# A change to a kernel

A Trainium2 kernel in Tile for eight cores. Each change is traced through the code before it is run; then its result is given, and at the end why.

## The inputs

From the reference program:

~~~python
kernel_name = 'mk_prb_d1_jaxref_r2_17cfbd'
~~~

The reference program's inputs, by name, type and shape, before any split over the cores:

~~~text
L0_attn_x: bfloat16 [4, 2048, 512]
L0_attn_wq: bfloat16 [512, 512]
L0_attn_wk: bfloat16 [512, 512]
L0_attn_wv: bfloat16 [512, 512]
L0_attn_wo: bfloat16 [512, 512]
L0_ffn_Wq: bfloat16 [512, 512]
L0_ffn_bq: bfloat16 [512]
L0_ffn_Wk: bfloat16 [512, 512]
L0_ffn_bk: bfloat16 [512]
L0_ffn_Wv: bfloat16 [512, 512]
L0_ffn_bv: bfloat16 [512]
L0_ffn_Wp: bfloat16 [512, 512]
L0_ffn_bp: bfloat16 [512]
L0_ffn_Wr: bfloat16 [15, 512]
L0_ffn_br: bfloat16 [15]
L0_ffn_Ws: bfloat16 [2, 512]
L0_ffn_bs: bfloat16 [2]
L0_ffn_temperature: bfloat16 [16, 1, 1]
L0_ffn_query_embedding: bfloat16 [16, 1, 32]
~~~

## The kernel

This version passes the check below.

~~~python
import contextlib
import math
from collections import deque
import numpy as np
import concourse.bass as bass
import concourse.tile as tile
from concourse import mybir
from concourse.replica_groups import get_cc_xor_peer_info
F32 = mybir.dt.float32
BF = mybir.dt.bfloat16
AF = mybir.ActivationFunctionType
OP = mybir.AluOpType
AX = mybir.AxisListType
D = 512
HD = 32
NH = 8
HC = NH * HD
T = 2048
NT = T // 128
CH = ("core_a", "core_b")
EPS_ATT = 1e-6
EPS_LN = 1e-5
KB = 1024
def BC(ap, axis, n):
    shape = list(ap.shape)
    shape[axis] = n
    return ap.broadcast_to(shape)
def input_shard_spec():
    spec = {"L0_attn_x": (CH, None, None)}
    for k in ("wq", "wk", "wv"):
        spec["L0_attn_" + k] = (None, "hbm")
    for k in ("Wq", "Wk", "Wv"):
        spec["L0_ffn_" + k] = ("hbm", None)
    for k in ("bq", "bv"):
        spec["L0_ffn_" + k] = ("hbm",)
    for k in ("temperature", "query_embedding"):
        spec["L0_ffn_" + k] = ("hbm", None, None)
    return spec
def kernel(tc, ins, outs):
    nc = tc.nc
    out = outs[0]
    x = ins["L0_attn_x"]
    groups = [list(range(8))]
    pe, dve, act, pool, sp = nc.tensor, nc.vector, nc.scalar, nc.gpsimd, nc.sync
    with contextlib.ExitStack() as es:
        def sb(name, bufs=1):
            return es.enter_context(tc.sbuf_pool(name=name, bufs=bufs))
        const, big, ov = sb("const"), sb("big"), sb("ov")
        wk1, wk2, wk3 = sb("wk1", 1), sb("wk2", 2), sb("wk3", 3)
        pqr, pqn, pp = sb("pqr", 3), sb("pqn", 2), sb("pp", 4)
        pl, pat, pst = sb("pl", 4), sb("pat", 10), sb("pst", 12)
        ps_s = es.enter_context(tc.psum_pool(name="ps_s", bufs=2))
        ps_a = es.enter_context(tc.psum_pool(name="ps_a", bufs=1))
        ps_o = es.enter_context(tc.psum_pool(name="ps_o", bufs=1))
        es.enter_context(tc.manual_schedule())
        def rowb(src, n):
            return BC(src.rearrange("(o n) -> o n", o=1), 0, 128)
        def ctile(shape, dt, name):
            return const.tile(shape, dt, name=name)
        xq = [ov.tile([128, 4, D], BF, name=f"xq{i}", offset=4 * i * KB) for i in range(4)]
        tmpb = ctile([128, NH], BF, "tmpb")
        qe = ctile([NH, HD], BF, "qe")
        bqb, bvb, bpb = ctile([128, HC], BF, "bqb"), ctile([128, HC], BF, "bvb"), ctile([128, D], BF, "bpb")
        b17 = ctile([128, 17], BF, "b17")
        wrs = ctile([17, D], BF, "wrs")
        wl = {k: big.tile([128, 4, HC], BF, name="l" + k) for k in ("wq", "wk", "wv")}
        wo = big.tile([128, 4, D], BF, name="wo")
        WT = {k: big.tile([128, 4, HC], BF, name="t" + k) for k in ("Wq", "Wk", "Wv")}
        WpT = big.tile([128, 4, D], BF, name="WpT")
        for t in range(4):
            sp.dma_start(out=xq[0][:, t, :], in_=x[0, t * 128:(t + 1) * 128, :])
        def load_x(i):
            sp.dma_start(out=xq[i][:], in_=x[0, i * 512:(i + 1) * 512, :].rearrange("(t p) n -> p t n", p=128))
        for k in ("Wq", "Wk", "Wv"):
            sp.dma_start_transpose(out=WT[k][:], in_=ins["L0_ffn_" + k][:, :])
            if k == "Wk":
                load_x(1)
        act.dma_start(out=tmpb[:], in_=rowb(ins["L0_ffn_temperature"][:, 0, 0], NH))
        act.dma_start(out=qe[:], in_=ins["L0_ffn_query_embedding"][:, 0, :])
        act.dma_start(out=bqb[:], in_=rowb(ins["L0_ffn_bq"][:], HC))
        act.dma_start(out=bvb[:], in_=rowb(ins["L0_ffn_bv"][:], HC))
        load_x(2)
        load_x(3)
        pid = sp.partition_id()
        hf = pid % 2
        halves = (hf * HC, HC - hf * HC)
        for k in ("wv", "wk", "wq"):
            sp.dma_start(out=wl[k][:], in_=ins["L0_attn_" + k].rearrange("(c p) n -> p c n", p=128))
        for j, o in enumerate(halves):
            sp.dma_start_transpose(out=WpT[:, 2 * j:2 * j + 2, :], in_=ins["L0_ffn_Wp"][:, bass.ds(o, HC)])
        def late_loads():
            sp.dma_start(out=bpb[:], in_=rowb(ins["L0_ffn_bp"][:], D))
            sp.dma_start(out=b17[:, 0:2], in_=rowb(ins["L0_ffn_bs"][:], 2))
            sp.dma_start(out=b17[:, 2:17], in_=rowb(ins["L0_ffn_br"][:], 15))
            for j, o in enumerate(halves):
                sp.dma_start(out=wo[:, 2 * j:2 * j + 2, :],
                             in_=ins["L0_attn_wo"][bass.ds(o, HC), :].rearrange("(c p) n -> p c n", p=128))
                sp.dma_start(out=wrs[0:2, j * HC:(j + 1) * HC], in_=ins["L0_ffn_Ws"][:, bass.ds(o, HC)])
                sp.dma_start(out=wrs[2:17, j * HC:(j + 1) * HC], in_=ins["L0_ffn_Wr"][:, bass.ds(o, HC)])
        xts = {t: xq[t // 4][:, t % 4, :] for t in range(NT)}
        xw = ctile([128, 512], BF, "xw")
        dve.memset(xw[:], 0.0)
        epsb = ctile([128, 2], F32, "epsb")
        dve.memset(epsb[:, 0:1], EPS_LN)
        dve.memset(epsb[:, 1:2], 0.0)
        ident = ctile([128, 128], BF, "ident")
        pool.memset(ident[:], 1.0)
        pool.affine_select(out=ident[:], in_=ident[:], pattern=[[-1, 128]], base=0, channel_multiplier=1,
                           compare_op=OP.is_equal, fill=0.0)
        mhalf = ctile([128, 16], F32, "mhalf")
        pool.memset(mhalf[:], -0.5)
        spr = ctile([128, NH], F32, "spr")
        qer = ctile([128, NH], F32, "qer")
        qesp = ctile([128, 2], F32, "qesp")
        spa, spe = ctile([128, NH], F32, "spa"), ctile([128, NH], F32, "spe")
        pool.tensor_scalar(out=spa[:], in0=tmpb[:], scalar1=0.0, scalar2=2.0, op0=OP.min, op1=OP.mult)
        pool.tensor_tensor(out=spa[:], in0=spa[:], in1=tmpb[:], op=OP.subtract)
        act.activation(out=spe[:], in_=spa[:], func=AF.Exp)
        pool.tensor_scalar(out=spe[:], in0=spe[:], scalar1=1.0, scalar2=None, op0=OP.add)
        act.activation(out=spe[:], in_=spe[:], func=AF.Ln)
        act.activation(out=spa[:, 0:1], in_=epsb[:, 1:2], func=AF.Sqrt)
        def softplus():
            pool.tensor_scalar(out=spr[:], in0=tmpb[:], scalar1=0.0, scalar2=None, op0=OP.max)
            pool.tensor_tensor(out=spr[:], in0=spr[:], in1=spe[:], op=OP.add)
            pool.tensor_scalar(out=spr[:], in0=spr[:], scalar1=1.0 / math.sqrt(HD), scalar2=None, op0=OP.mult)
        caus = ctile([128, 128], BF, "caus")
        bmask = ctile([128, 4, 33], BF, "bmask")
        V = big.tile([128, NT, NH, 33], BF, name="V")
        vl = [big.tile([128, 4, NH, 33], BF, name=f"vl{i}") for i in range(2)]
        def late_consts():
            pool.memset(V[:, :, :, 32:33], 1.0)
            for v in vl:
                pool.memset(v[:, :, :, 32:33], 1.0)
            pool.memset(caus[:], 1.0)
            pool.affine_select(out=caus[:], in_=caus[:], pattern=[[1, 128]], base=0, channel_multiplier=-1,
                               compare_op=OP.is_ge, fill=0.0)
            pool.memset(bmask[:], 0.0)
            for h in range(4):
                pool.memset(bmask[h * 32:(h + 1) * 32, h, :], 1.0)
        xnT = big.tile([128, NT, 4, 128], BF, name="xnT")
        hn = big.tile([128, 2, 8, HC], BF, name="hn")
        ln_o = big.tile([128, 2, 8, HC], BF, name="ln_o")
        rden = big.tile([128, NH, NT], F32, name="rden")
        KR = [big.tile([128, 4, 512], BF, name=f"KR{g}") for g in range(2)]
        wrsT = ctile([128, 4, 17], BF, "wrsT")
        mv, rst = ctile([128, NT, 2], F32, "mv"), ctile([128, NT], F32, "rst")
        head_mode, rot = [True], [0]
        def psum_o(shape, dt):
            if head_mode[0]:
                rot[0] = (rot[0] + 1) % 3
                if rot[0] < 2:
                    return ps_s.tile(shape, dt, name="S", tag="S")
            return ps_o.tile(shape, dt, name="O", tag="O")
        step = [-1]
        todo = {}
        def after(d, f):
            todo.setdefault(step[0] + d, []).append(f)
        def run_todo(upto):
            while True:
                ks = [k for k in todo if k <= upto]
                if not ks:
                    return
                for f in todo.pop(min(ks)):
                    f()
        def ln_stats(t):
            st = wk3.tile([128, 6], F32, name="bst")
            dve.bn_stats(out=st[:], in_=xts[t])
            dve.bn_aggr(out=mv[:, t, :], in_=st[:])
        def ln_rstd(t0, n):
            pool.tensor_scalar(out=rst[:, t0:t0 + n], in0=mv[:, t0:t0 + n, 1], scalar1=EPS_LN, scalar2=None, op0=OP.add)
            pool.tensor_tensor(out=rst[:, t0:t0 + n], in0=rst[:, t0:t0 + n], in1=mhalf[:, 0:n], op=OP.pow)
        nmr = ctile([128, NT], F32, "nmr")
        def ln_nmr(t0, n):
            pool.tensor_tensor(out=nmr[:, t0:t0 + n], in0=mv[:, t0:t0 + n, 0], in1=rst[:, t0:t0 + n], op=OP.mult)
            pool.tensor_scalar(out=nmr[:, t0:t0 + n], in0=nmr[:, t0:t0 + n], scalar1=-1.0, scalar2=None, op0=OP.mult)
        xn_n = [0]
        def xn_tile():
            xn_n[0] += 1
            return ov.tile([128, 2, D], BF, name="xn", offset=(16 + 2 * (xn_n[0] % 8)) * KB)
        def ln_norm(t, eng, xn):
            if eng is act:
                act.activation(out=xn, in_=xts[t], func=AF.Identity, scale=rst[:, t:t + 1], bias=nmr[:, t:t + 1])
            else:
                dve.tensor_scalar(out=xn, in0=xts[t], scalar1=mv[:, t, 0:1], scalar2=rst[:, t:t + 1],
                                  op0=OP.subtract, op1=OP.mult)
        def ln_pe(t, xns, eng):
            n = len(xns)
            p = psum_o([128, n, 4, 128], BF)
            for i, xn in enumerate(xns):
                for c in range(4):
                    pe.transpose(p[:, i, c, :], xn[:, c * 128:(c + 1) * 128], ident[:])
            if eng is act:
                act.copy(out=xnT[:, t:t + n, :, :], in_=p[:])
            else:
                dve.tensor_copy(out=xnT[:, t:t + n, :, :], in_=p[:])
        def ln_dma(t, n=2, eng=dve):
            xn = xn_tile()
            for i in range(n):
                ln_norm(t + i, eng, xn[:, i, :])
            sp.dma_start_transpose(out=xnT[:, t:t + n, :, :].rearrange("p t c s -> p (t c) s"),
                                   in_=xn[:].rearrange("p t f -> p (t f)"))
        def wrs_T():
            p = psum_o([128, 4, 18], BF)
            for c in range(4):
                pe.transpose(p[:, c, 0:17], wrs[:, c * 128:(c + 1) * 128], ident[0:17, 0:17])
            dve.tensor_copy(out=wrsT[:], in_=p[:, :, 0:17])
        def qe_T():
            p = psum_o([128, NH], BF)
            for r in range(4):
                pe.transpose(p[32 * r:32 * r + 32, :], qe[:], ident[0:NH, 0:NH])
            softplus()
            dve.tensor_tensor(out=qer[:], in0=p[:], in1=spr[:], op=OP.mult)
            for r in range(4):
                pool.tensor_copy(out=qesp[32 * r:32 * r + 32, :],
                                 in_=qer[32 * r:32 * r + 32, :].rearrange("p (g h) -> p g h", h=4)[:, :, r])
        def k_part(n):
            p = psum_o([128, 3, 128], F32)
            for h in range(3):
                for c in range(4):
                    for r in range(4):
                        pe.matmul(p[32 * r:32 * r + 32, h, :], lhsT=WT["Wk"][:, c, 32 * h:32 * h + 32],
                                  rhs=xnT[:, 4 * n + r, c, :],
                                  start=(c == 0), stop=(c == 3))
            dve.tensor_copy(out=KR[0][:, 0:3, n * 128:(n + 1) * 128], in_=p[:])
        def k_round(h):
            p = psum_o([128, 4, 128], F32)
            for c in range(4):
                for r in range(4):
                    pe.matmul(p[32 * r:32 * r + 32, :, :], lhsT=WT["Wk"][:, c, 32 * h:32 * h + 32],
                              rhs=xnT[:, :, c, :].rearrange("p (j r) s -> p r j s", r=4)[:, r],
                              start=(c == 0), stop=(c == 3))
            dve.tensor_copy(out=KR[h // 4][:, h % 4, :], in_=p[:].rearrange("p j s -> p (j s)"))
        ones1 = ctile([1, 128], BF, "ones1")
        dve.memset(ones1[:], 1.0)
        def v_round(n, j, eng=dve):
            p = psum_o([128, 2, NH, 32], F32)
            t0 = 4 * n + 2 * j
            for tt in range(2):
                for c in range(4):
                    pe.matmul(p[:, tt, :, :], lhsT=xnT[:, t0 + tt, c, :],
                              rhs=WT["Wv"][:, c, :], start=(c == 0), stop=(c == 3 and eng is dve))
                if eng is act:
                    pe.matmul(p[:, tt, :, :], lhsT=ones1[:], rhs=bvb[0:1, :], start=False, stop=True)
            if eng is act:
                act.copy(out=V[:, t0:t0 + 2, :, 0:32], in_=p[:])
                return
            dve.tensor_tensor(out=V[:, t0:t0 + 2, :, 0:32], in0=p[:],
                              in1=BC(bvb[:].rearrange("p (o h d) -> p o h d", o=1, d=32), 1, 2), op=OP.add)
        qn, QR = {}, {}
        def q_round(n, t0, nt, h0, nh, fast=False, between=None):
            w = nh * HD
            p = psum_o([128, nt, w], F32)
            for tt in range(nt):
                t = 4 * n + t0 + tt
                for c in range(4):
                    pe.matmul(p[:, tt, :], lhsT=xnT[:, t, c, :],
                              rhs=WT["Wq"][:, c, h0 * HD:h0 * HD + w], start=(c == 0), stop=(c == 3))
            qf = wk2.tile([128, nt, w], F32, name="qf")
            dve.tensor_tensor(out=qf[:], in0=p[:],
                              in1=BC(bqb[:, h0 * HD:h0 * HD + w].rearrange("p (o n) -> p o n", o=1), 1, nt), op=OP.add)
            sq = wk1.tile([128, nt * nh, HD], F32, name="sq")
            ss = wk2.tile([128, nt * nh], F32, name="ss")
            f = wk2.tile([128, nt, nh], F32, name="qfac")
            if n not in qn:
                qn[n] = pqn.tile([128, 4, HC], BF, name="qn")
            e = dve if fast else pool
            q3 = qf[:].rearrange("p t (h d) -> p (t h) d", d=HD)
            dve.tensor_tensor(out=sq[:], in0=q3, in1=q3, op=OP.mult)
            dve.tensor_reduce(out=ss[:], in_=sq[:], axis=AX.X, op=OP.add)
            if fast:
                act.activation(out=ss[:], in_=ss[:], func=AF.Sqrt, bias=epsb[:, 1:2])
                between()
                dve.reciprocal(out=ss[:], in_=ss[:])
            else:
                pool.tensor_tensor(out=ss[:], in0=ss[:], in1=mhalf[:, 0:nt * nh], op=OP.pow)
            e.tensor_tensor(out=f[:], in0=ss[:].rearrange("p (t h) -> p t h", t=nt),
                            in1=BC(spr[:, h0:h0 + nh].rearrange("p (o h) -> p o h", o=1), 1, nt), op=OP.mult)
            e.tensor_tensor(out=qn[n][:, t0:t0 + nt, h0 * HD:h0 * HD + w].rearrange("p t (h d) -> p t h d", d=HD),
                            in0=qf[:].rearrange("p t (h d) -> p t h d", d=HD),
                            in1=BC(f[:].rearrange("p t (h o) -> p t h o", o=1), 3, HD), op=OP.mult)
        def qr_round(h, eng=dve):
            p = psum_o([128, 4, 128], BF)
            for t in range(4):
                for r in range(4):
                    pe.transpose(p[32 * r:32 * r + 32, t, :], qn[0][:, t, 32 * h:32 * h + 32], ident[:])
            if (0, 0) not in QR:
                QR[0, 0] = pqr.tile([128, 4, 512], BF, name="QR")
            d = QR[0, 0][:, h, :].rearrange("p (t n) -> p t n", t=4)
            if eng is act:
                act.activation(out=d, in_=p[:], func=AF.Identity, bias=qer[:, h:h + 1])
            else:
                dve.tensor_scalar(out=d, in0=p[:], scalar1=qer[:, h:h + 1], scalar2=None, op0=OP.add)
        def qt_round(g, n):
            p = psum_o([128, 4, 128], BF)
            for t in range(4):
                pe.transpose(p[:, t, :], qn[n][:, t, g * 128:(g + 1) * 128], ident[:])
            qt = wk2.tile([128, 512], BF, name="QT")
            dve.tensor_scalar(out=qt[:].rearrange("p (t n) -> p t n", t=4), in0=p[:],
                              scalar1=qesp[:, g:g + 1], scalar2=None, op0=OP.add)
            QR[g, n] = pqr.tile([128, 4, 512], BF, name="QR")
            qd = nc.dram_tensor(f"qd{g}{n}", [128, 512], BF)
            sp.dma_start(out=qd[:, :], in_=qt[:])
            for r in range(4):
                sp.dma_start(out=QR[g, n][32 * r:32 * r + 32, :, :], in_=qd[:, :].rearrange("(h d) s -> d h s", h=4))
        banks, blocks = [], []
        def block(h, q0, ql, fin=None, acc_of=None, a0=0):
            blocks.append((h, q0, ql, fin, acc_of, a0))
            return len(blocks) - 1
        def key_tiles(ql, j0, j1):
            per = 512 // ql
            return [[4 * (j + i) + r for i in range(per)] for j in range(j0, j1, per) for r in range(4)]
        ids = [block(h, 0, 512, None, 0, 4 * h) for h in range(3)]
        for j in range(4):
            for h in range(3):
                for kts in key_tiles(512, j, j + 1):
                    banks.append((ids[h], kts, kts[0] == 0, kts[0] == 15))
        order = [(h, 0, 512) for h in range(3, NH)]
        for q0, ql in ((512, 512), (1024, 512), (1536, 256), (1792, 256)):
            order += [(h, q0, ql) for h in range(NH)]
        for (h, q0, ql) in order:
            bid = block(h, q0, ql, (q0 // 256, ql // 256) if h == NH - 1 else None)
            lst = key_tiles(ql, 0, 4)
            for i, kts in enumerate(lst):
                banks.append((bid, kts, i == 0, i == len(lst) - 1))
        steps = [banks[i:i + 3] for i in range(0, len(banks), 3)]
        ns = len(steps)
        first_use = {}
        for i, st in enumerate(steps):
            for (bid, *_) in st:
                first_use.setdefault((blocks[bid][0], blocks[bid][1] // 512), i)
        S, P = {}, {}
        acc = {}
        ajobs = {r: deque() for r in range(4)}
        AT, a_done, live = {}, {}, [0]
        def emit_qk(i):
            S[i] = ps_s.tile([128, 3, 512], F32, name="S", tag="S")
            rows = set()
            for s, (bid, kts, first, last) in enumerate(steps[i]):
                h, q0, ql = blocks[bid][:3]
                for m, kt in enumerate(kts):
                    r, j = kt % 4, kt // 4
                    rows.add(r)
                    pe.matmul(S[i][:, s, m * ql:(m + 1) * ql],
                              lhsT=KR[h // 4][32 * r:32 * r + 32, h % 4, j * 128:(j + 1) * 128],
                              rhs=QR[h // 4, q0 // 512][32 * r:32 * r + 32, h % 4, q0 % 512:q0 % 512 + ql], start=True, stop=True)
            if len(rows) == 3:
                r = ({0, 1, 2, 3} - rows).pop()
                if ajobs[r] and live[0] < 10 and (not crit or crit[0][0] > i):
                    return a_round(*ajobs[r].popleft())
            return None
        def a_round(h, n):
            g, r = h // 4, h % 4
            p = psum_o([128, 4, 128], F32)
            for c in range(4):
                pe.matmul(p[:, c, :], lhsT=lT["wk", g, n][32 * r:32 * r + 32, c * 128:(c + 1) * 128],
                          rhs=lT["wq", g, n][32 * r:32 * r + 32, c * 128:(c + 1) * 128], start=True, stop=True)
            live[0] += 1
            def evac():
                AT[h, n] = pat.tile([128, 4, 128], BF, name="AT")
                dve.tensor_tensor(out=AT[h, n][:], in0=p[:], in1=BC(caus[:].rearrange("p (o t) -> p o t", o=1), 1, 4),
                                  op=OP.mult)
                a_done[n] = a_done.get(n, 0) + 1
            return evac
        def emit_exp(i):
            n = len(steps[i])
            P[i] = pp.tile([128, 3, 512], BF, name="P")
            act.activation(out=P[i][:, 0:n, :], in_=S[i][:, 0:n, :], func=AF.Exp)
        fin_q = []
        def pv_parts(i):
            lst = list(enumerate(steps[i]))
            for s, (bid, kts, first, last) in lst[:-1]:
                if last and blocks[bid][4] in (None, 0) and lst[s + 1][1][2] and blocks[lst[s + 1][1][0]][4] is None:
                    return lst[:s + 1], lst[s + 1:]
            return lst, []
        def emit_pv(i, part):
            for s, (bid, kts, first, last) in part:
                h, q0, ql, fin, acc_of, a0 = blocks[bid]
                nq = ql // 128
                if first:
                    if acc_of is None:
                        acc[bid] = ps_a.tile([128, nq * 33], F32, name="A", tag="A")
                    elif acc_of == bid:
                        acc[bid] = ps_a.tile([128, 396], F32, name="A", tag="A")
                    else:
                        acc[bid] = acc[acc_of]
                a = acc[bid][:, a0 * 33:(a0 + nq) * 33].rearrange("p (t e) -> p t e", e=33)
                opens = acc_of is None or acc_of == bid
                for m, kt in enumerate(kts):
                    for qt in range(nq):
                        pe.matmul(a[:, qt, :], lhsT=P[i][:, s, m * ql + qt * 128:m * ql + (qt + 1) * 128],
                                  rhs=V[:, kt, h, :], start=(opens and first and m == 0 and qt == 0),
                                  stop=(last and m == len(kts) - 1), skip_group_check=True)
                if last:
                    t0 = q0 // 128
                    rd = rden[:, h, t0:t0 + nq]
                    dve.reciprocal(out=rd, in_=a[:, :, 32])
                    dve.tensor_tensor(
                        out=hn[:, :, t0 // 2:(t0 + nq) // 2, h * 32:(h + 1) * 32].rearrange("p s m d -> p m s d"),
                        in0=a[:, :, 0:32].rearrange("p (m s) d -> p m s d", s=2),
                        in1=BC(rd.rearrange("p (m s o) -> p m s o", s=2, o=1), 3, 32), op=OP.mult)
                    if fin is not None:
                        fin_q.append(fin)
        lT, l_ok, kna, St = {}, set(), {}, {}
        def lp_round(which, g, n):
            d = lT[which, g, n] = pl.tile([128, 512], BF, name="l" + which)
            p = psum_o([128, 512], F32)
            for c in range(4):
                pe.matmul(p[:], lhsT=wl[which][:, c, g * 128:(g + 1) * 128], rhs=xnT[:, 4 * n:4 * n + 4, c, :],
                          start=(c == 0), stop=(c == 3))
            xs = wk2.tile([128, 512], BF, name="lxs")
            dve.tensor_copy(out=xs[:], in_=p[:])
            e = wk2.tile([128, 512], BF, name="lxe")
            def f1():
                act.activation(out=e[:], in_=xs[:], func=AF.Exp)
            def f2():
                dve.tensor_scalar(out=e[:], in0=e[:], scalar1=1.0, scalar2=None, op0=OP.min)
                dve.scalar_tensor_tensor(out=d[:], in0=xs[:], scalar=1.0, in1=e[:], op0=OP.add, op1=OP.max)
                l_ok.add((which, g, n))
                if which == "wq":
                    for h in range(4 * g, 4 * g + 4):
                        ajobs[h % 4].append((h, n))
            after(1, f1)
            after(2, f2)
        def lv_round(n, j):
            p = psum_o([128, 2, HC], F32)
            for tt in range(2):
                t = 4 * n + 2 * j + tt
                for c in range(4):
                    pe.matmul(p[:, tt, :], lhsT=xnT[:, t, c, :], rhs=wl["wv"][:, c, :],
                              start=(c == 0), stop=(c == 3))
            dve.tensor_copy(out=vl[n % 2][:, 2 * j:2 * j + 2, :, 0:32], in_=p[:].rearrange("p t (h d) -> p t h d", d=32))
        def kn_round(n):
            p = psum_o([128, 2, 4, 128], BF)
            for g in range(2):
                for c in range(4):
                    pe.transpose(p[:, g, c, :], lT["wk", g, n][:, c * 128:(c + 1) * 128], ident[:])
            kna[n] = wk1.tile([128, 2, 4, 128], BF, name="kna")
            dve.tensor_copy(out=kna[n][:], in_=p[:])
        bm = bmask[:].rearrange("p h e -> p (h e)")
        def delta_round(gcs):
            k = len(gcs)
            p = psum_o([128, k, 132], F32)
            for i, (g, c) in enumerate(gcs):
                pe.matmul(p[:, i, :], lhsT=kna[c // 4][:, g, c % 4, :], rhs=vl[(c // 4) % 2][:, c % 4, 4 * g:4 * g + 4, :],
                          start=True, stop=True)
            dl = wk2.tile([128, k, 132], F32, name="dl")
            dve.tensor_copy(out=dl[:], in_=p[:])
            for i, (g, c) in enumerate(gcs):
                if c == 0:
                    run = dl[:, i, :]
                else:
                    run = wk3.tile([128, 132], F32, name=f"srun{g}")[:]
                    pool.tensor_tensor(out=run, in0=dl[:, i, :], in1=St["run", g], op=OP.add)
                St["run", g] = run
                s = St[c + 1, g] = pst.tile([128, 132], BF, name="st")
                pool.tensor_tensor(out=s[:], in0=run, in1=bm, op=OP.mult)
        def o_round(c):
            n = c // 4
            p = psum_o([128, NH, 33], F32)
            for g in range(2):
                if c > 0:
                    pe.matmul(p[:, 4 * g:4 * g + 4, :], lhsT=lT["wq", g, n][:, (c % 4) * 128:(c % 4 + 1) * 128],
                              rhs=St[c, g][:], start=(g == 0), stop=False, skip_group_check=True)
                for h in range(4 * g, 4 * g + 4):
                    pe.matmul(p[:, h, :], lhsT=AT[h, n][:, c % 4, :], rhs=vl[n % 2][:, c % 4, h, :],
                              start=(c == 0 and h == 0), stop=True, skip_group_check=True)
            live[0] -= NH if c % 4 == 3 else 0
            d = wk2.tile([128, NH], F32, name="lden")
            dve.tensor_scalar(out=d[:], in0=p[:, :, 32], scalar1=EPS_ATT, scalar2=None, op0=OP.add)
            dve.reciprocal(out=d[:], in_=d[:])
            dve.tensor_tensor(out=ln_o[:, c % 2, c // 2, :].rearrange("p (h d) -> p h d", d=32), in0=p[:, :, 0:32],
                              in1=BC(d[:].rearrange("p (h o) -> p h o", o=1), 2, 32), op=OP.mult)
        def xchg(src, m0, n, name):
            own = wk2.tile([128, 2, HC], BF, name="xo")[:, 0:n]
            peer = wk2.tile([128, 2, HC], BF, name="xp")[:, 0:n]
            with tc.collective(replica_groups=groups, shared_outs=[peer], sems=2) as cc:
                passed = cc.remote_sem_update_broadcast(cc.sems[1]).ins
                for arm in tc.SwitchCoreId([mybir.EngineType.Pool], n=128):
                    to = get_cc_xor_peer_info(arm.logical, 1)
                    cc.remote_dma(peer, src[:, 1 - arm.logical % 2, m0:m0 + n, :], remote_sem=cc.sems[0],
                                  pid=to.peer_pid, routing_id=to.peer_routing_id, dma_engine_mask=to.peer_dma_mask)
                cc.wait_inc(cc.sems[0], 16, acquire=[peer])
                cc.wait_inc(cc.sems[1], passed.remote_sem_inc(), acquire=[peer])
            sp.dma_start(out=own, in_=src[:, bass.ds(hf, 1), m0:m0 + n, :].rearrange("p o m d -> p (o m) d"))
            return own, peer
        def toT(parts, n, name):
            p = psum_o([128, n, 4, 128], BF)
            for i in range(n):
                for c in range(4):
                    pe.transpose(p[:, i, c, :], parts[c // 2][:, i, (c % 2) * 128:(c % 2 + 1) * 128], ident[:])
            d = wk2.tile([128, 2, 4, 128], BF, name=name)[:, 0:n]
            dve.tensor_copy(out=d[:], in_=p[:])
            return d
        xd = x[0].rearrange("(m s p) f -> s p m f", s=2, p=128)
        rr, rr_ok = {}, set()
        def lin_out(n):
            box = {}
            def go():
                box["p"] = xchg(ln_o, 2 * n, 2, "lx")
                box["x"] = wk1.tile([128, 2, D], BF, name="xr")
                sp.dma_start(out=box["x"][:], in_=xd[bass.ds(hf, 1), :, 2 * n:2 * n + 2, :].rearrange("s p m f -> p (s m) f"))
            def tr():
                box["T"] = toT(box["p"], 2, "hT")
                b = rr[n] = wk2.tile([128, 2, D], F32, name="rr")
                pool.tensor_tensor(out=b[:], in0=box["x"][:],
                                   in1=BC(bpb[:].rearrange("p (o f) -> p o f", o=1), 1, 2), op=OP.add)
            def mm(i):
                p = psum_o([128, 512], F32)
                for c in range(4):
                    pe.matmul(p[:], lhsT=box["T"][:, i, c, :], rhs=wo[:, c, :], start=(c == 0), stop=(c == 3))
                dve.tensor_tensor(out=rr[n][:, i, :], in0=p[:], in1=rr[n][:, i, :], op=OP.add)
                if i:
                    rr_ok.add(n)
            return [(go, 0, 0), (tr, 550, 4), (lambda: mm(0), 1050, 2), (lambda: mm(1), 1050, 0)]
        every_n = [0]
        def finish(m0, n):
            box = {}
            G = wk2.tile([128, 2], F32, name="G")
            def go():
                box["p"] = xchg(hn, m0, n, "hx")
            def tr():
                box["T"] = toT(box["p"], n, "hT")
            def logits():
                p = psum_o([128, n, 17], F32)
                for i in range(n):
                    for c in range(4):
                        pe.matmul(p[:, i, :], lhsT=box["T"][:, i, c, :], rhs=wrsT[:, c, :], start=(c == 0), stop=(c == 3))
                l = wk2.tile([128, n, 17], F32, name="lg")
                dve.tensor_tensor(out=l[:], in0=p[:], in1=BC(b17[:].rearrange("p (o e) -> p o e", o=1), 1, n), op=OP.add)
                m = wk2.tile([128, n, 2], F32, name="lm")
                dve.tensor_reduce(out=m[:, :, 0], in_=l[:, :, 0:2], axis=AX.X, op=OP.max)
                dve.tensor_reduce(out=m[:, :, 1], in_=l[:, :, 2:17], axis=AX.X, op=OP.max)
                dve.tensor_tensor(out=l[:, :, 0:2], in0=l[:, :, 0:2], in1=BC(m[:, :, 0:1], 2, 2), op=OP.subtract)
                dve.tensor_tensor(out=l[:, :, 2:17], in0=l[:, :, 2:17], in1=BC(m[:, :, 1:2], 2, 15), op=OP.subtract)
                e = wk2.tile([128, n, 17], F32, name="le")
                after(1, lambda: act.activation(out=e[:], in_=l[:], func=AF.Exp))
                def gates():
                    z = wk2.tile([128, n, 4], F32, name="lz")
                    t8 = wk2.tile([128, n, 8], F32, name="t8")
                    for i in range(n):
                        dve.max(out=t8[:, i, :], in_=e[:, i, 2:17])
                    dve.tensor_reduce(out=z[:, :, 0], in_=e[:, :, 0:2], axis=AX.X, op=OP.add)
                    dve.tensor_reduce(out=z[:, :, 1], in_=e[:, :, 2:17], axis=AX.X, op=OP.add)
                    dve.tensor_reduce(out=z[:, :, 2], in_=t8[:, :, 0:3], axis=AX.X, op=OP.add)
                    dve.reciprocal(out=z[:, :, 0:2], in_=z[:, :, 0:2])
                    sw = wk2.tile([128, n, 2], F32, name="sw")
                    dve.tensor_tensor(out=sw[:], in0=e[:, :, 0:2], in1=BC(z[:, :, 0:1], 2, 2), op=OP.mult)
                    u = wk2.tile([128, n, 2], F32, name="lu")
                    dve.tensor_tensor(out=u[:, :, 0], in0=sw[:, :, 0], in1=sw[:, :, 1], op=OP.add)
                    dve.scalar_tensor_tensor(out=u[:, :, 1], in0=z[:, :, 2], scalar=3.0, in1=z[:, :, 1], op0=OP.mult, op1=OP.mult)
                    dve.tensor_tensor(out=u[:], in0=u[:], in1=sw[:], op=OP.mult)
                    dve.tensor_reduce(out=G[:, 0:n], in_=u[:], axis=AX.X, op=OP.add)
                    dve.tensor_scalar(out=G[:, 0:n], in0=G[:, 0:n], scalar1=2.0, scalar2=None, op0=OP.mult)
                after(2, gates)
            mine = wk2.tile([128, 2, D], BF, name="mine")[:, 0:n]
            def wp(i):
                p = psum_o([128, 512], F32)
                for c in range(4):
                    pe.matmul(p[:], lhsT=box["T"][:, i, c, :], rhs=WpT[:, c, :], start=(c == 0), stop=(c == 3))
                dve.scalar_tensor_tensor(out=mine[:, i, :], in0=p[:], scalar=G[:, i:i + 1],
                                         in1=rr[m0 // 2][:, (m0 + i) % 2, :], op0=OP.mult, op1=OP.add)
            def send():
                ev = ov.tile([128, 8, n, D], BF, name="every", offset=16 * KB * (every_n[0] % 2))
                every_n[0] += 1
                with tc.collective(replica_groups=groups, shared_outs=[ev[:]], sems=1) as cc:
                    inc = cc.remote_dma_broadcast_einops(
                        ev[:].rearrange("p r t f -> p r (t f)"), mine.rearrange("p t f -> p (t f)"),
                        remote_sem=cc.sems[0], repeat="R p f -> S p R f")
                    cc.wait_inc(cc.sems[0], inc, acquire=[ev[:]])
                def store():
                  for i in range(n):
                    for b in range(4):
                        sp.dma_start(out=out[b, (m0 + i) * 256:(m0 + i + 1) * 256, :].rearrange("(s p) f -> p s f", p=128),
                                     in_=ev[:, 2 * b:2 * b + 2, i, :])
                after(6, store)
            items = [(go, 0, 0), (tr, 270 * n, 4), (logits, 200 * n, 1)]
            items += [(lambda i=i: wp(i), 1050, 3 if i == 0 else 0) for i in range(n)]
            items.append((send, 0, 0))
            return items
        def keep_warm(n):
            warm = ps_o.tile([128, 512], F32, name="O", tag="O")
            for i in range(n):
                pe.matmul(warm[:], lhsT=xw[:, 0:128], rhs=xw[:], start=True, stop=True)
        keep_warm(14)
        xn = [xn_tile(), xn_tile()]
        for t in range(4):
            ln_stats(t)
            if t % 2:
                ln_rstd(t - 1, 2)
        for j in range(2):
            for i in range(2):
                ln_norm(2 * j + i, dve, xn[j][:, i, :])
            ln_pe(2 * j, [xn[j][:, 0, :], xn[j][:, 1, :]], dve if j else act)
        qe_T()
        ln_stats(4)
        ln_stats(5)
        ln_rstd(4, 2)
        ln_nmr(4, 2)
        def meanwhile():
            k_part(0)
            act.activation(out=nmr[:, 15:16], in_=epsb[:, 1:2], func=AF.Exp)
            v_round(0, 0, act)
            v_round(0, 1, act)
        q_round(0, 0, 4, 0, 4, True, meanwhile)
        ln_dma(4, 2, act)
        keep_warm(6)
        qr_round(0)
        ln_stats(6)
        ln_stats(7)
        ln_rstd(6, 2)
        qr_round(1)
        qr_round(2, act)
        head_mode[0] = False
        late_consts()
        early = {
            0: [lambda: ln_dma(6)] + [lambda t=t: ln_stats(t) for t in (8, 9)],
            1: [lambda: k_part(1)] + [lambda t=t: ln_stats(t) for t in (10, 11)] + [lambda: ln_rstd(8, 4)],
            2: [lambda: v_round(1, 0), lambda: ln_dma(8), lambda: ln_dma(10)],
            3: [lambda: v_round(1, 1)] + [lambda t=t: ln_stats(t) for t in range(12, 16)] + [lambda: ln_rstd(12, 4)],
            4: [lambda: k_part(2)],
            5: [lambda: v_round(2, 0), lambda: ln_dma(12), lambda: ln_dma(14), late_loads],
            6: [lambda: v_round(2, 1)],
            8: [lambda: k_part(3)],
            9: [lambda: v_round(3, 0)],
            10: [lambda: v_round(3, 1)],
        }
        crit = []
        def need(dl, cost, f, *a):
            crit.append((dl, len(crit), cost, lambda: f(*a)))
        need(first_use[3, 0] - 4, 1050, k_round, 3)
        need(first_use[3, 0] - 3, 600, qr_round, 3)
        for n in range(4):
            for g in range(2):
                if n == 0 and g == 0:
                    continue
                dl = first_use[4 * g, n]
                if n == 0:
                    need(dl - 13, 1700, q_round, 0, 0, 4, 4, 4)
                elif g == 0:
                    for j in range(2):
                        need(dl - 18 + 2 * j, 1050, q_round, n, 2 * j, 2, 0, NH)
                need(dl - 8, 300, qt_round, g, n)
        for h in range(4, NH):
            need(first_use[h, 0] - 3, 1050, k_round, h)
        crit = deque(sorted(crit))
        bg = deque()
        def push(items, ready=None):
            for j, (f, cost, d) in enumerate(items):
                bg.append((ready if j == 0 else None, f, cost, d))
        def lin_proj(n):
            it = [(lambda j=j: lv_round(n, j), 1050, 0) for j in range(2)]
            for k in ("wk", "wq"):
                it += [(lambda k=k, g=g: lp_round(k, g, n), 1050, 1 if g else 0) for g in range(2)]
            return it
        def lin_state(n):
            return [(lambda: kn_round(n), 550, 0)] + [(lambda x=x: delta_round([(g, 4 * n + c) for g, c in x]), 250, 0) for x in (
                [(0, 0), (0, 1), (0, 2)], [(1, 0), (1, 1), (1, 2)], [(0, 3), (1, 3)])]
        def lin_o(n):
            return [(lambda c=c: o_round(c), 400, 0) for c in range(4 * n, 4 * n + 4)]
        def all_l(n):
            return lambda: all((k, g, n) in l_ok for k in ("wk", "wq") for g in range(2))
        push([(wrs_T, 150, 0)])
        push(lin_proj(0))
        for n in range(4):
            push(lin_state(n), all_l(n))
            if n < 3:
                push(lin_proj(n + 1))
            push(lin_o(n), lambda n=n: a_done.get(n, 0) == NH)
            push(lin_out(n))
        fins = deque()
        last_bg = [0]
        def pop_from(q, i, state):
            if not q:
                return None
            ready, f, cost, d = q[0]
            if i < state[0] + d or (ready is not None and not ready()):
                return None
            q.popleft()
            state[0] = i
            return f, cost
        fin_state = [0]
        RATE = 580
        credit = 0
        held = []
        emit_qk(0)
        for i in range(ns):
            step[0] = i
            emit_exp(i)
            run_todo(i)
            used = None
            if i + 1 < ns:
                used = emit_qk(i + 1)
            if i > 0:
                emit_pv(i - 2, held)
                now, held = pv_parts(i - 1)
                emit_pv(i - 1, now)
            if used:
                used()
            while fin_q:
                m0, n = fin_q.pop(0)
                fins.extend((None if j else (lambda m0=m0: m0 // 2 in rr_ok), f, c, d)
                            for j, (f, c, d) in enumerate(finish(m0, n)))
            for f in early.get(i, ()):
                f()
            if i < 11:
                continue
            credit = min(credit + RATE, 2 * RATE)
            while crit and crit[0][0] <= i:
                _, _, cost, f = crit.popleft()
                f()
                credit -= cost
            if used:
                credit -= 230
            elif credit > 0:
                it = pop_from(fins, i, fin_state)
                if it is None and crit and crit[0][0] <= i + 6:
                    _, _, cost, f = crit.popleft()
                    it = f, cost
                if it is None and i > 12:
                    it = pop_from(bg, i, last_bg)
                if it is not None:
                    it[0]()
                    credit -= it[1]
        emit_pv(ns - 2, held)
        emit_pv(ns - 1, list(enumerate(steps[ns - 1])))
        while fin_q:
            m0, n = fin_q.pop(0)
            fins.extend((None, f, c, d) for (f, c, d) in finish(m0, n))
        head_mode[0] = True
        run_todo(10 ** 6)
        for q in (bg, fins):
            while q:
                step[0] += 1
                while any(ajobs.values()):
                    for r in range(4):
                        if ajobs[r]:
                            a_round(*ajobs[r].popleft())()
                q.popleft()[1]()
                run_todo(10 ** 6)
~~~

## The check

Each version is built for the chip and then run in the instruction-level simulator with its race detector on. The run must end, and the outputs must be finite and agree with the reference within bounds. A version can fail by a data race, a semaphore race, a deadlock, NaN or inf, wrong values, a read of memory that it has not written, or a refusal by the build. The simulator fills memory that was never written with NaN and refuses most reads of bytes that still belong to an earlier tile. Tile gives a tile its slot at its first write; tiles of one tag take their slots in the order in which the code first writes them, while other ready work may be reordered; a deadlock over slots is found when the kernel is built.

## Change 1, to the kernel above

~~~diff
--- before.py
+++ after.py
@@ -290,6 +290,7 @@
                 act.activation(out=d, in_=p[:], func=AF.Identity, bias=qer[:, h:h + 1])
             else:
                 dve.tensor_scalar(out=d, in0=p[:], scalar1=qer[:, h:h + 1], scalar2=None, op0=OP.add)
+        qd_n = [0]
         def qt_round(g, n):
             p = psum_o([128, 4, 128], BF)
             for t in range(4):
@@ -298,7 +299,8 @@
             dve.tensor_scalar(out=qt[:].rearrange("p (t n) -> p t n", t=4), in0=p[:],
                               scalar1=qesp[:, g:g + 1], scalar2=None, op0=OP.add)
             QR[g, n] = pqr.tile([128, 4, 512], BF, name="QR")
-            qd = nc.dram_tensor(f"qd{g}{n}", [128, 512], BF)
+            qd_n[0] += 1
+            qd = nc.dram_tensor(f"qd{qd_n[0]}", [128, 512], BF)
             sp.dma_start(out=qd[:, :], in_=qt[:])
             for r in range(4):
                 sp.dma_start(out=QR[g, n][32 * r:32 * r + 32, :, :], in_=qd[:, :].rearrange("(h d) s -> d h s", h=4))
@@ -513,7 +515,7 @@
                     rr_ok.add(n)
             return [(go, 0, 0), (tr, 550, 4), (lambda: mm(0), 1050, 2), (lambda: mm(1), 1050, 0)]
         every_n = [0]
-        def finish(m0, n):
+        def finish(m0, n, last=False):
             box = {}
             G = wk2.tile([128, 2], F32, name="G")
             def go():
@@ -574,9 +576,73 @@
                                      in_=ev[:, 2 * b:2 * b + 2, i, :])
                 after(6, store)
             items = [(go, 0, 0), (tr, 270 * n, 4), (logits, 200 * n, 1)]
+            if last:
+                items.insert(1, (flag_send, 0, 0))
             items += [(lambda i=i: wp(i), 1050, 3 if i == 0 else 0) for i in range(n)]
             items.append((send, 0, 0))
             return items
+        flag, flags = ctile([128, 1], BF, "flag"), ctile([128, 8, 1], BF, "flags")
+        nbad = ctile([128, 1], mybir.dt.int32, "nbad")
+        ones2 = ctile([128, 128], BF, "ones2")
+        pool.memset(ones2[:], 1.0)
+        def flag_make():
+            ok = wk1.tile([128, NH, NT], F32, name="ok")
+            dve.tensor_scalar(out=ok[:], in0=rden[:], scalar1=1e-30, scalar2=None, op0=OP.is_ge)
+            dve.scalar_tensor_tensor(out=ok[:], in0=rden[:], scalar=1e20, in1=ok[:], op0=OP.is_le, op1=OP.mult)
+            o1 = wk1.tile([128, 1], F32, name="ok1")
+            dve.tensor_reduce(out=o1[:], in_=ok[:], axis=AX.XY, op=OP.min)
+            bad = wk1.tile([128, 1], BF, name="bad")
+            dve.tensor_scalar(out=bad[:], in0=o1[:], scalar1=-1.0, scalar2=1.0, op0=OP.mult, op1=OP.add)
+            p = ps_a.tile([128, 1], F32, name="A", tag="A")
+            pe.matmul(p[:], lhsT=ones2[:], rhs=bad[:], start=True, stop=True)
+            dve.tensor_copy(out=flag[:], in_=p[:])
+        def flag_send():
+            with tc.collective(replica_groups=groups, shared_outs=[flags[:]], sems=1) as cc:
+                inc = cc.remote_dma_broadcast_einops(flags[:], flag[:], remote_sem=cc.sems[0], repeat="R p f -> S p R f")
+                cc.wait_inc(cc.sems[0], inc, acquire=[flags[:]])
+        def flag_sum():
+            dve.tensor_reduce(out=nbad[:], in_=flags[:, :, 0], axis=AX.X, op=OP.max)
+        def shifted():
+            for n in range(4):
+                for j in range(2):
+                    q_round(n, 2 * j, 2, 0, NH)
+                for g in range(2):
+                    qt_round(g, n)
+                for tq in range(4):
+                    t = 4 * n + tq
+                    for h in range(NH):
+                        sc = [ps_s.tile([128, 3, 512], F32, name="S", tag="S") for _ in range(2)]
+                        m = wk2.tile([128, 2], F32, name="sm")
+                        pb = [pp.tile([128, 3, 512], BF, name="P") for _ in range(2)]
+                        for k in range(2):
+                            for i in range(2):
+                                r = 2 * k + i
+                                pe.matmul(sc[k][:, i, :],
+                                          lhsT=QR[h // 4, n][32 * r:32 * r + 32, h % 4, tq * 128:(tq + 1) * 128],
+                                          rhs=KR[h // 4][32 * r:32 * r + 32, h % 4, :], start=True, stop=True)
+                            dve.tensor_reduce(out=m[:, k:k + 1], in_=sc[k][:, 0:2, :], axis=AX.XY, op=OP.max)
+                        dve.tensor_scalar(out=m[:, 0:1], in0=m[:, 0:1], scalar1=m[:, 1:2], scalar2=-1.0,
+                                          op0=OP.max, op1=OP.mult)
+                        a = ps_a.tile([128, 33], F32, name="A", tag="A")
+                        for k in range(2):
+                            act.activation(out=pb[k][:, 0:2, :], in_=sc[k][:, 0:2, :], func=AF.Exp, bias=m[:, 0:1])
+                            p = ps_o.tile([128, 8, 128], BF, name="O", tag="O")
+                            for i in range(8):
+                                pe.transpose(p[:, i, :], pb[k][:, i // 4, i % 4 * 128:(i % 4 + 1) * 128], ident[:])
+                            pt = pp.tile([128, 3, 512], BF, name="P")[:, 0:2, :].rearrange("p a (j s) -> p (a j) s", s=128)
+                            dve.tensor_copy(out=pt, in_=p[:])
+                            for i in range(8):
+                                pe.matmul(a[:], lhsT=pt[:, i, :], rhs=V[:, 4 * (i % 4) + 2 * k + i // 4, h, :],
+                                          start=(k == 0 and i == 0), stop=(k == 1 and i == 7))
+                        rd = wk2.tile([128, 1], F32, name="srd")
+                        dve.reciprocal(out=rd[:], in_=a[:, 32:33])
+                        dve.tensor_scalar(out=hn[:, t % 2, t // 2, h * 32:(h + 1) * 32], in0=a[:, 0:32],
+                                          scalar1=rd[:], scalar2=None, op0=OP.mult)
+            for n in range(4):
+                for _, f, *_ in [(0, *it) for it in lin_out(n) + finish(2 * n, 2)]:
+                    f()
+                    step[0] += 1
+                    run_todo(10 ** 6)
         def keep_warm(n):
             warm = ps_o.tile([128, 512], F32, name="O", tag="O")
             for i in range(n):
@@ -679,7 +745,7 @@
             state[0] = i
             return f, cost
         fin_state = [0]
-        RATE = 580
+        RATE = 900
         credit = 0
         held = []
         emit_qk(0)
@@ -723,9 +789,10 @@
                     credit -= it[1]
         emit_pv(ns - 2, held)
         emit_pv(ns - 1, list(enumerate(steps[ns - 1])))
+        flag_make()
         while fin_q:
             m0, n = fin_q.pop(0)
-            fins.extend((None, f, c, d) for (f, c, d) in finish(m0, n))
+            fins.extend((None, f, c, d) for (f, c, d) in finish(m0, n, True))
         head_mode[0] = True
         run_todo(10 ** 6)
         for q in (bg, fins):
@@ -737,3 +804,7 @@
                             a_round(*ajobs[r].popleft())()
                 q.popleft()[1]()
                 run_todo(10 ** 6)
+        flag_sum()
+        head_mode[0] = False
+        with tc.If(nc.values_load(nbad[0:1, 0:1]) > 0):
+            shifted()
~~~

### Trace

1. Hunks in diff order.
 - `qt_round`: the DRAM scratch name becomes `qd{qd_n[0]}`, from a counter.
 - `finish`: gains `last`, which inserts `flag_send` at item 1.
 - New const tiles `flag`, `flags`, `nbad`, `ones2`.
 - `flag_make`: reads `rden`, uses wk1 tags `ok`, `ok1`, `bad` and ps_a tag "A".
 - `flag_send`: one broadcast with one semaphore. `flag_sum`: DVE reduce into `nbad`.
 - `shifted`: redoes q, attention, exchange and store; touches `qn`, `QR`, `KR`, `V`, `hn`, tags "S", "A", "O", "P", "sm", "srd".
 - `RATE` 580 to 900.
 - Tail: `flag_make()`, `finish(m0, n, True)`, `flag_sum()`, then `shifted()` under `tc.If`.

2. DRAM names. The main pass calls `qt_round` for every (g, n) except (0, 0): seven calls, qd1 to qd7. `shifted` adds eight, qd8 to qd15. Under the old names `shifted` would have repeated qd10 and others; with the counter each name is created once, and each is written by `sp.dma_start(out=qd[:, :], in_=qt[:])` before the four reads of it. Closed.

3. Does `flag_send` run exactly once? Banks: 48 + 80 + 256 + 128 = 512, so 171 steps, the last holding two banks. The last block is (7, 1792, 256), and it ends in step 170, whose PV comes after the loop. The previous `fin` block, (7, 1536, 256), ends at bank 448, step 149. So one entry reaches the tail's `while fin_q`, giving one `finish(6 + 1, 1, True)` and one `flag_send`. `flag_make` is traced before it, so `flag` is written first. Closed.

4. Are the flag values sound? `rden` is [128, 8, 16], and every h and t is covered by the blocks. In-range values give `ok` = 1, min 1, `bad` = -1 + 1 = 0. The matmul with `ones2` sums over 128 partitions into all rows, and `flag` = 0. Every core receives eight flags, so `nbad` agrees across cores and all take one branch. The 4-byte "A" tile fits the bank that held 1584 bytes, and it is a bf16 by bf16 matmul with fp32 output. Closed.

5. Space, in bytes per partition, padded to 32.
 - const 5984 + 352 = 6336; big 74624; ov 32768.
 - wk1 6144 + 576 = 6720; wk2 2 × (17664 + 64) = 35456; wk3 3360.
 - pqr 12288, pqn 4096, pp 12288, pl 8192, pat 10240, pst 3456.
 - Total 209824, against about 208 KiB, the usable size that the Trainium skill's SBUF page gives. About 3,000 bytes remain.
 PSUM: 2 × 3 + 1 + 1 = 8 banks, unchanged; the `[128, 8, 128]` BF tile is 2048 bytes, one bank. Closed.

6. `RATE` 900: can `rr[2]` be asked for before `rr[0]` is consumed? Tag `rr` has two slots, and `rr[0]` is last read by `wp` of m0 = 1 or less. The loop pops at most one background item per step, and there are 18 per n (6 + 4 + 4 + 4), so `lin_out(2)` begins after more than 50 items plus the steps used by a_rounds and crit work, near step 90. The first finish is queued near step 43, once bank 128 is done, and begins once `rr_ok` holds 0. For `rr[3]`, finish of q0 = 512 is queued near step 85, against well past 110. No inversion appears.

7. Operands in `shifted`. Scores put 128 queries on partitions: `QR` slice [32, 128] as lhsT and `KR` [32, 512] as rhs, both starting at partition 32r, output one bank. The max is over 0:2 of two tiles; `m` becomes -max. Exp takes it as bias. Transposed probability block i is row r = 2k + i // 4, key column block j = i % 4, key tile 4j + r, which matches `V[:, 4 * (i % 4) + 2 * k + i // 4, h, :]`. Closed; values would be right.

8. Which tiles does `shifted` reach by a Python name kept from the main pass? `KR`, `V`, `hn`, `spr`, `qesp` are single-buffer tiles with their own tags, so they persist. `QR[g, n]` is reassigned by `qt_round`. `qn` is different: `if n not in qn:` guards `qn[n] = pqn.tile([128, 4, HC], BF, name="qn")`. Is any n absent when `shifted` runs?

9. Running the main pass. n = 0: the head call `q_round(0, 0, 4, 0, 4, True, meanwhile)` creates `qn[0]`. n = 1, 2, 3: `need(dl - 18 + 2 * j, 1050, q_round, n, 2 * j, 2, 0, NH)` creates `qn[1]`, `qn[2]`, `qn[3]`. All four keys exist, so in `shifted` the guard is false for each n, and `q_round(0, 0, 2, 0, 8)` writes the old `qn[0]` while `qt_round` reads it.

10. Slots of tag "qn": `pqn` has `bufs=2`. Four tiles in order: `qn[0]`, `qn[1]` take the two slots. In the passing kernel the last reader of `qn[0]` is `qt_round(1, 0)`, after which its slot goes to `qn[2]`; `qn[1]` likewise to `qn[3]`. A release depends on all accessors of the tile. After the change the accessors of `qn[0]` include the writes and transposes in `shifted`, and those of `qn[1]` too, at n = 1.

11. The cycle. The first write of `qn[2]` (the Pool multiply in `q_round(2, 0, 2, 0, 8)`) needs the slot of `qn[0]` or `qn[1]`. Both are released only after the `If` block. The `If` follows `flag_sum`, which follows `flag_make`, which reads `rden` of all queries; `rden` for q0 = 1024 needs `QR[0, 2]`, made from `qn[2]`. So `qn[2]` waits on `shifted`, and `shifted` waits on `qn[2]`. It does not depend on which way the branch goes, since the instructions are traced either way.

12. Forecast: the `qn` cycle is certain on every schedule and is found while slots are assigned at the build, ahead of any value. Were a stale handle treated instead as a plain access to a reused slot, the failure would be an access to another tile's bytes, which is less likely. The flag path and the space total hold. A deadlock over the two "qn" slots is expected.

Verdict before the run: it deadlocks (chance of passing: 8 in 100).

### Result

The version deadlocked.

~~~text
concourse.bass_interp.DeadlockException: Deadlock detected!
Tile qn_2636 (needed by I-2641, InstTensorTensor from kernel.py::278) is waiting for a slot of tag 'qn' (without tag= or offset=, a tile's tag is its name) of pool 'pqn' (bufs=2); all of that tag's slots are held by qn_1233, qn_326.
Tile O_2755 (needed by I-2756, InstMatmult from kernel.py::512) is waiting for a slot of tag 'O' (without tag= or offset=, a tile's tag is its name) of pool 'ps_o' (bufs=1); all of that tag's slots are held by O_2730.
If the tiles on a line above must be live at the same time, raise bufs= for their tag or give some of them another tag.
Core 0, ins I-2672, InstTensorTensor from kernel.py::507 deadlocked waiting for instruction I-2641, InstTensorTensor from kernel.py::278 to start in instruction I-2672
Core 0, ins I-2707, InstTensorTensor from kernel.py::275 deadlocked waiting for instruction I-2672, InstTensorTensor from kernel.py::507 to start in instruction I-2707
Core 0, ins I-2708, InstTensorTensor from kernel.py::276 deadlocked waiting for instruction I-2707, InstTensorTensor from kernel.py::275 to complete in instruction I-2708
Core 0, ins I-2709, InstTensorTensor from kernel.py::278 deadlocked waiting for instruction I-2708, InstTensorTensor from kernel.py::276 to complete in instruction I-2709
Core 0, ins I-2735, InstTensorTensor from kernel.py::513 deadlocked waiting for instruction I-2672, InstTensorTensor from kernel.py::507 to complete in instruction I-2735
Core 0, ins I-2757, InstMatmult from kernel.py::512 deadlocked waiting for instruction I-2756, InstMatmult from kernel.py::512 to start in instruction I-2757
Core 0, ins I-2758, InstMatmult from kernel.py::512 deadlocked waiting for instruction I-2757, InstMatmult from kernel.py::512 to start in instruction I-2758
Core 0, ins I-2760, InstTensorTensor from kernel.py::513 deadlocked waiting for instruction I-2672, InstTensorTensor from kernel.py::507 to complete in instruction I-2760
[cut]
~~~

## Trying a fix

Steps 9 to 11 found it: qn_326 and qn_1233 are `qn[0]` and `qn[1]`, kept live by `shifted`; qn_2636 is `qn[2]`, awaited by I-2641. A repair must give `shifted` fresh "qn" tiles; emptying the dictionary there leaves the main pass alone.

~~~diff
--- before.py
+++ after.py
@@ -604,4 +604,5 @@
             dve.tensor_reduce(out=nbad[:], in_=flags[:, :, 0], axis=AX.X, op=OP.max)
         def shifted():
+            qn.clear()
             for n in range(4):
                 for j in range(2):
~~~

With `qn` empty, `q_round` makes one tile per n inside `shifted`, so the four main tiles are released after their own `qt_round` calls. The four new ones rotate through the same two slots with no added space. The O_2755 wait hangs on the Pool instruction at line 507 behind I-2641 and should go too. What remains open is scheduling and semaphores of the collectives inside the `If`, which the deadlock hid. Chance of passing: 77 in 100.

The patched version passed the check.

The run confirms that fresh tiles in `shifted` remove the build deadlock, the "O" wait with it, and that nothing else in the check then fails. It does not show that the branch was taken, and the patched version was not run on a chip. The patch cures the fault and takes back no part of the change. `qn.pop(n, None)` at the top of the n loop in `shifted` would serve as well.

## Why change 1 failed

The rule that decides the case is that a tile's slot is freed only after all its accessors, whether or not a branch that holds some of them is taken. It comes from Tile's release rule, with the count from the code's `bufs=2`. In the kernel before the change the guard `if n not in qn:` was safe, because nothing used `qn[0]` again once `qt_round(1, 0)` had read it.

On a chip. The build stops while the instructions are being ordered, so no program exists and nothing reaches a chip.

The trace in hindsight. The forecast was right. Steps 9 to 11 decided it: the false guard, the two slots, and the path from `qn[2]` through `rden` to the `If`. The recounts agree: 512 banks and 171 steps, seven plus eight scratch names, 209824 bytes with about 3,000 left. Step 6 rested on estimated step numbers (near 90, past 110); the patched version, which keeps `RATE` 900, met no slot inversion there. Its run also raised no complaint about space or the scratch names. Whether it ever took the `If` branch is not shown, so step 7's values stay open. The trace named no second fault, only an unlikely alternative outcome for the same handles.

To carry over. When an added late pass calls helpers that cache tiles in a Python dict, check whether its keys are already present: a reused handle lengthens the old tile's life, and in a rotating pool a later tile that the pass depends on may need that slot.
